# A change to a kernel

A Trainium2 kernel in Tile. Each change is traced through the code before it is run; then its result is given, and at the end why.

## The inputs

From the reference program:

~~~python
kernel_name = 'mk_flamingo_gated_d4_seqx_r8_a0c88b'
~~~

The reference program's inputs, by name, type and shape:

~~~text
x: float32 [8, 256, 128]
ctx_1024: float32 [8, 256, 128]
g_xattn: float32 [4]
g_ffn: float32 [4]
L0_xattn_random_features: float32 [8, 32]
L0_ffn_W_qkv: float32 [128, 384]
L0_ffn_b_qkv: float32 [384]
L0_ffn_W_gate: float32 [128, 8]
L0_ffn_b_gate: float32 [8]
L0_ffn_W_experts: float32 [8, 128, 128]
L0_ffn_b_experts: float32 [8, 128]
L1_xattn_Wq: float32 [128, 512]
L1_xattn_Wkv: float32 [128, 1024]
L1_xattn_Wout: float32 [512, 128]
L1_xattn_bout: float32 [128]
L1_ffn_w_router: float32 [128, 8]
L1_ffn_fc1_w: float32 [8, 128, 256]
L1_ffn_fc2_w: float32 [8, 128, 128]
L1_ffn_gate_w: float32 [128, 256]
L1_ffn_up_w: float32 [128, 256]
L1_ffn_down_w: float32 [256, 128]
L2_xattn_Wq: float32 [128, 128]
L2_xattn_bq: float32 [128]
L2_xattn_Wk: float32 [128, 128]
L2_xattn_bk: float32 [128]
L2_xattn_Wv: float32 [128, 128]
L2_xattn_bv: float32 [128]
L2_xattn_Wo: float32 [128, 128]
L2_xattn_bo: float32 [128]
L2_ffn_shared_w1: float32 [128, 512]
L2_ffn_shared_b1: float32 [512]
L2_ffn_shared_w2: float32 [512, 128]
L2_ffn_shared_b2: float32 [128]
L2_ffn_router_w: float32 [128, 8]
L2_ffn_router_b: float32 [8]
L2_ffn_exp_w1: float32 [8, 128, 512]
L2_ffn_exp_b1: float32 [8, 512]
L2_ffn_exp_w2: float32 [8, 512, 128]
L2_ffn_exp_b2: float32 [8, 128]
L3_xattn_Wq: float32 [128, 128]
L3_xattn_bq: float32 [128]
L3_xattn_Wk: float32 [128, 128]
L3_xattn_bk: float32 [128]
L3_xattn_Wv: float32 [128, 128]
L3_xattn_bv: float32 [128]
L3_xattn_Wo: float32 [128, 128]
L3_xattn_bo: float32 [128]
L3_ffn_sim_matrix: float32 [128, 16]
L3_ffn_gates: float32 [16]
L3_ffn_q_proj: float32 [16, 128, 128]
L3_ffn_k_proj: float32 [16, 128, 128]
L3_ffn_v_proj: float32 [16, 128, 128]
L3_ffn_o_proj: float32 [16, 128, 128]
~~~

## The kernel

This version passes the check below.

~~~python
import math
from contextlib import ExitStack
import concourse.bass as bass
import concourse.tile as tile
from concourse import bass_isa, mybir
from concourse.masks import make_identity
from concourse._compat import with_exitstack
F32 = mybir.dt.float32
U32 = mybir.dt.uint32
AF = mybir.ActivationFunctionType
ALU = mybir.AluOpType
AX = mybir.AxisListType
P = 128
D = 128
B = 8
S = 256
NG = 4
NT = 4
W = NT * P
LN_EPS = 1e-5
LOWEST = -3.4028234663852886e38
PSUM = bass.MemoryType.PSUM
@with_exitstack
def gated_blocks_kernel(ctx: ExitStack, tc: tile.TileContext, a, out, sublayers=8):
    nc = tc.nc
    ctx.enter_context(nc.allow_non_contiguous_dma(reason="small biases"))
    const = ctx.enter_context(tc.tile_pool(name="const", bufs=1))
    wts = ctx.enter_context(tc.tile_pool(name="wts", bufs=1))
    act = ctx.enter_context(tc.tile_pool(name="act", bufs=2))
    small = ctx.enter_context(tc.tile_pool(name="small", bufs=4))
    psum = ctx.enter_context(tc.tile_pool(name="psum", bufs=2, space=PSUM))
    def cst(shape, name, dt=F32):
        return const.tile(shape, dt, tag=name, name=name)
    def wt(shape, name, tag=None):
        return wts.tile(shape, F32, tag=tag or name, name=name)
    def ps(tag):
        return psum.tile([P, 512], F32, tag=f"ps_{tag}", name=f"ps_{tag}")
    def load(dst, src):
        nc.sync.dma_start(out=dst, in_=src)
    xs = []
    for g in range(NG):
        xg = cst([P, NT, D], f"x{g}")
        load(xg, a["x"].flatten_outer_dims()[g * W : (g + 1) * W, :].rearrange("(t p) d -> p t d", p=P))
        xs.append(xg)
    def big():
        return wts.tile([P, 8192], F32, tag="big", name="big")
    big0 = big()
    ctx_tok = big0[:, 0:2048].rearrange("p (n d) -> p n d", d=D)
    ctx_sq = big0[:, 2048:4096]
    for g in range(NG):
        load(
            ctx_tok[:, g * NT : (g + 1) * NT, :],
            a["ctx_1024"].flatten_outer_dims()[g * W : (g + 1) * W, :].rearrange("(t p) d -> p t d", p=P),
        )
    ident = cst([P, P], "ident")
    make_identity(nc, ident)
    ones_row = cst([1, P], "ones_row")
    nc.gpsimd.memset(ones_row, 1.0)
    ones_sq = cst([P, P], "ones_sq")
    nc.gpsimd.memset(ones_sq, 1.0)
    neg_half = cst([P, 16], "neg_half")
    nc.gpsimd.memset(neg_half, -0.5)
    keep = cst([P, P], "keep")
    nc.gpsimd.affine_select(
        out=keep, in_=ones_sq, pattern=[[1, P]], compare_op=ALU.is_ge, fill=0.0, base=0, channel_multiplier=-1
    )
    hmask = cst([P, 16], "hmask")
    nc.gpsimd.affine_select(
        out=hmask, in_=ones_sq[:, 0:16], pattern=[[-8, 16]], compare_op=ALU.is_ge, fill=0.0, base=0, channel_multiplier=1
    )
    nc.gpsimd.affine_select(
        out=hmask, in_=hmask, pattern=[[8, 16]], compare_op=ALU.is_ge, fill=0.0, base=7, channel_multiplier=-1
    )
    bmask = cst([P, 4, 9], "bmask")
    nc.gpsimd.affine_select(
        out=bmask.rearrange("p j d -> p (j d)"), in_=ones_sq[:, 0:36], pattern=[[-32, 4], [0, 9]],
        compare_op=ALU.is_ge, fill=0.0, base=0, channel_multiplier=1,
    )
    nc.gpsimd.affine_select(
        out=bmask.rearrange("p j d -> p (j d)"), in_=bmask.rearrange("p j d -> p (j d)"), pattern=[[32, 4], [0, 9]],
        compare_op=ALU.is_ge, fill=0.0, base=31, channel_multiplier=-1,
    )
    iota_i = cst([P, 16], "iota_i", mybir.dt.int32)
    nc.gpsimd.iota(iota_i, pattern=[[1, 16]], base=0, channel_multiplier=0)
    iota = cst([P, 16], "iota")
    nc.gpsimd.tensor_copy(iota, iota_i)
    tgx = cst([P, 4], "tgx")
    tgf = cst([P, 4], "tgf")
    for t, n in ((tgx, "g_xattn"), (tgf, "g_ffn")):
        raw = small.tile([P, 4], F32, tag="graw", name="graw", bufs=2)
        load(raw, a[n].partition_broadcast(P))
        nc.scalar.activation(t, raw, AF.Tanh)
    def staged(src, rows, cols):
        t = act.tile([P, 384], F32, tag="stage", name="stage")
        load(t[0:rows, 0:cols], src)
        return t[0:rows, 0:cols]
    def padded(name, tag):
        t = wt([P, 16, 32], name, tag)
        nc.gpsimd.memset(t, 0.0)
        return t
    def padded_bias(src, name):
        t = wt([P, 4], name)
        nc.gpsimd.memset(t, 0.0)
        for r in range(4):
            load(t[32 * r : 32 * r + 8, :], src.rearrange("(c r d) -> r d c", r=4, d=8)[r])
        return t
    def bcast(src, name, n):
        t = wt([P, n], name)
        load(t, src.partition_broadcast(P))
        return t
    def row(src, name):
        t = wt([1, src.shape[0]], name)
        load(t, src.unsqueeze(0))
        return t
    dm_scale = 128.0 ** (-0.25)
    rf = wt([P, 32], "rf")
    for h in range(16):
        load(rf[8 * h : 8 * h + 8, :], a["L0_xattn_random_features"])
    nc.vector.tensor_scalar_mul(rf, rf, dm_scale)
    bd = wt([P, 16, 32], "bd")
    nc.gpsimd.tensor_tensor(
        bd, hmask.unsqueeze(2).to_broadcast([P, 16, 32]), rf.unsqueeze(1).to_broadcast([P, 16, 32]), ALU.mult
    )
    hmask_n = wt([P, 16], "hmask_n")
    nc.vector.tensor_scalar_mul(hmask_n, hmask, -0.5 * dm_scale * dm_scale)
    bdh = wt([P, 16, 32], "bdh")
    nc.vector.tensor_copy(bdh, hmask_n.unsqueeze(2).to_broadcast([P, 16, 32]))
    bdf = bd.rearrange("p h m -> p (h m)")
    bdhf = bdh.rearrange("p h m -> p (h m)")
    def head_weights(wq, bq, wk, bk, wv, bv, n, tags):
        r = {}
        for w, b, k in ((wq, bq, "q"), (wk, bk, "k")):
            r["w" + k] = padded(f"w{k}{n}", tags[k])
            nc.gpsimd.tensor_copy(r["w" + k][:, :, 0:8], w.rearrange("p (h d) -> p h d", d=8))
            r["b" + k] = padded_bias(b, f"b{k}{n}")
        r["wv"] = wt([P, D], f"wv{n}")
        nc.gpsimd.tensor_copy(r["wv"], wv)
        r["bv"] = bcast(bv, f"bv{n}", D)
        return r
    def transposed(src):
        st = staged(src, P, D)
        pt = ps("m")
        nc.tensor.transpose(pt[:, 0:P], st, ident)
        t = act.tile([P, 384], F32, tag="stage", name="stage_t")
        nc.vector.tensor_copy(t[:, 0:P], pt[:, 0:P])
        return t[:, 0:P]
    def head_weights_t(pre, n, tags):
        r = {}
        for k in ("q", "k"):
            w = transposed(a[f"{pre}_W{k}"])
            r["w" + k] = padded(f"w{k}{n}", tags[k])
            nc.gpsimd.tensor_copy(r["w" + k][:, :, 0:8], w.rearrange("p (h d) -> p h d", d=8))
            r["b" + k] = padded_bias(a[f"{pre}_b{k}"], f"b{k}{n}")
        for k in ("v", "o"):
            r["w" + k] = wt([P, D], f"w{k}{n}")
            nc.gpsimd.tensor_copy(r["w" + k], transposed(a[f"{pre}_W{k}"]))
        r["bv"] = bcast(a[f"{pre}_bv"], f"bv{n}", D)
        r["bo"] = row(a[f"{pre}_bo"], f"bo{n}")
        return r
    def layer_norm(g):
        xg = xs[g]
        st = small.tile([P, NT, 6], F32, tag="st", name="st", bufs=2)
        mv = small.tile([P, NT, 2], F32, tag="mv", name="mv", bufs=2)
        for t in range(NT):
            nc.vector.bn_stats(st[:, t, :], xg[:, t, :])
            nc.vector.bn_aggr(mv[:, t, :], st[:, t, :])
        ve = small.tile([P, NT], F32, tag="ve", name="ve")
        nc.vector.tensor_scalar_add(ve, mv[:, :, 1], LN_EPS)
        rstd = small.tile([P, NT], F32, tag="rstd", name="rstd")
        nc.gpsimd.tensor_tensor(rstd, ve, neg_half[:, 0:NT], ALU.pow)
        xn = act.tile([P, NT, D], F32, tag="xn", name="xn")
        pt = ps("m")
        for t in range(NT):
            nc.vector.tensor_scalar(
                xn[:, t, :], xg[:, t, :], mv[:, t, 0:1], rstd[:, t : t + 1], ALU.subtract, ALU.mult
            )
            nc.tensor.transpose(pt[:, t * P : (t + 1) * P], xn[:, t, :], ident)
        xnT = act.tile([P, W], F32, tag="xnT", name="xnT")
        nc.scalar.copy(xnT, pt)
        return xn, xnT
    def add_gated(g, t, src, gate):
        nc.vector.scalar_tensor_tensor(xs[g][:, t, :], src, gate, xs[g][:, t, :], ALU.mult, ALU.add)
    def heads_T(w, src, bias, scale, tag):
        dst = act.tile([P, 4, W], F32, tag=tag, name=tag)
        wf = w.rearrange("p h d -> p (h d)") if len(w.shape) == 3 else w
        for c in range(4):
            pp = ps("m")
            nc.tensor.matmul(pp, lhsT=wf[:, c * P : (c + 1) * P], rhs=src, start=True, stop=True)
            if bias is not None:
                nc.vector.tensor_scalar(dst[:, c, :], pp, bias[:, c : c + 1], scale, ALU.add, ALU.mult)
            elif scale != 1.0:
                nc.scalar.mul(dst[:, c, :], pp, scale)
            else:
                nc.scalar.copy(dst[:, c, :], pp)
        return dst
    def values16(w, srcT, bias):
        va = act.tile([P, 2, 16, 9], F32, tag="va", name="va")
        nc.gpsimd.memset(va[:, :, :, 8:9], 1.0)
        pp = ps("m")
        for t in range(2):
            nc.tensor.matmul(
                pp[:, t * P : (t + 1) * P], lhsT=srcT[:, t * P : (t + 1) * P], rhs=w, start=True, stop=True
            )
        for t in range(2):
            nc.vector.tensor_tensor(
                va[:, t, :, 0:8],
                pp[:, t * P : (t + 1) * P].rearrange("p (h d) -> p h d", d=8),
                bias.rearrange("p (h d) -> p h d", d=8),
                ALU.add,
            )
        return va
    def softmax_pair(sp, rounds):
        e = act.tile([P, 2, S], F32, tag="e", name="e", bufs=3)
        if not rounds:
            nm = small.tile([P, 2], F32, tag="nm", name="nm")
            nc.vector.tensor_reduce(nm, sp, AX.X, ALU.max, negate=True)
            for j in range(2):
                nc.scalar.activation(e[:, j, :], sp[:, j, :], AF.Exp, bias=nm[:, j : j + 1])
            return e
        s = act.tile([P, 2, S], F32, tag="s", name="s", bufs=2)
        nc.scalar.copy(s, sp)
        wk = act.tile([P, 2, S], F32, tag="wk", name="wk", bufs=2)
        nm = small.tile([P, 2], F32, tag="nm", name="nm")
        for j in range(2):
            for i in range(rounds):
                src = s if i == 0 else wk
                m8 = small.tile([P, 8], F32, tag="m8", name="m8")
                nc.vector.max(m8, src[:, j, :])
                if i == 0:
                    nc.gpsimd.tensor_scalar_mul(nm[:, j : j + 1], m8[:, 0:1], -1.0)
                    nc.scalar.activation(e[:, j, :], s[:, j, :], AF.Exp, bias=nm[:, j : j + 1])
                nc.vector.match_replace(wk[:, j, :], m8, src[:, j, :], LOWEST)
            nc.vector.scalar_tensor_tensor(
                e[:, j, :], wk[:, j, :], LOWEST, e[:, j, :], ALU.is_equal, ALU.mult
            )
        return e
    def transposed_pair(e, on_act):
        pt = ps("t").rearrange("p (j n q) -> p j n q", j=2, n=2)
        for j in range(2):
            for n in range(2):
                nc.tensor.transpose(pt[:, j, n, :], e[:, j, n * P : (n + 1) * P], ident)
        eT = act.tile([P, 2, 2, P], F32, tag="eT", name="eT", bufs=3)
        if on_act:
            nc.scalar.copy(eT, pt)
        else:
            nc.vector.tensor_copy(eT, pt)
        return eT
    def in_stages(items, *stages):
        held = {}
        n = len(items)
        for i in range(n + len(stages) - 1):
            for k, stage in enumerate(stages):
                if 0 <= i - k < n:
                    held[i - k] = stage(items[i - k], held.get(i - k))
            held.pop(i - len(stages) + 1, None)
    def attention(prepare, done, rows, dh, rounds):
        R = P // rows
        n_o = 4 * R if 4 * R * (dh + 1) <= 512 else 2 * R
        ready = {}
        live = {}
        def scores(it, _):
            g, bb, qc, cp, r = it
            if g not in ready:
                ready[g] = prepare(g)
            qT, kT, _ = ready[g]
            q0 = (2 * bb + qc) * P
            k0 = 2 * bb * P
            sp = ps("s").rearrange("p (j k) -> p j k", j=2)
            for j in range(2):
                nc.tensor.matmul(
                    sp[:, j, :],
                    lhsT=qT[r * rows : (r + 1) * rows, 2 * cp + j, q0 : q0 + P],
                    rhs=kT[r * rows : (r + 1) * rows, 2 * cp + j, k0 : k0 + S],
                    start=True,
                    stop=True,
                )
            return softmax_pair(sp, rounds)
        def turn(it, e):
            return transposed_pair(e, on_act=bool(rounds))
        def weigh(it, eT):
            g, bb, qc, cp, r = it
            va = ready[g][2][bb]
            if r == 0 and (cp == 0 or n_o < 4 * R):
                live["o"] = ps("o")
            if r == 0 and cp == 0:
                live["o_sb"] = act.tile([P, 4 * R, dh], F32, tag="o_sb", name="o_sb")
            o, o_sb = live["o"], live["o_sb"]
            for j in range(2):
                h = (2 * cp + j) * R + r
                ho = h % n_o
                for n in range(2):
                    nc.tensor.matmul(
                        o[:, ho * (dh + 1) : (ho + 1) * (dh + 1)],
                        lhsT=eT[:, j, n, :],
                        rhs=va[:, n, h, :],
                        start=(n == 0),
                        stop=(n == 1),
                    )
            if r == R - 1 and (cp == 1 or n_o < 4 * R):
                h0 = 0 if n_o == 4 * R else cp * n_o
                ov = o[:, 0 : n_o * (dh + 1)].rearrange("p (h d) -> p h d", d=dh + 1)
                rec = small.tile([P, 16], F32, tag="rec", name="rec")
                nc.vector.reciprocal(rec[:, 0:n_o], ov[:, :, dh])
                nc.vector.tensor_tensor(
                    o_sb[:, h0 : h0 + n_o, :],
                    ov[:, :, 0:dh],
                    rec[:, 0:n_o].unsqueeze(2).to_broadcast([P, n_o, dh]),
                    ALU.mult,
                )
                if cp == 1:
                    done(g, 2 * bb + qc, o_sb.rearrange("p h d -> p (h d)"))
        items = [
            (g, bb, qc, cp, r)
            for g in range(NG) for bb in range(2) for qc in range(2) for cp in range(2) for r in range(R)
        ]
        in_stages(items, scores, turn, weigh)
    def top2(lg, E):
        m8 = small.tile([P, NT, 8], F32, tag="r_m8", name="r_m8", bufs=2)
        ix = small.tile([P, NT, 8], U32, tag="r_ix", name="r_ix", bufs=2)
        for t in range(NT):
            nc.vector.max(m8[:, t, :], lg[:, t, :])
            nc.vector.max_index(ix[:, t, :], m8[:, t, :], lg[:, t, :])
        fx = small.tile([P, NT, 2], F32, tag="r_fx", name="r_fx", bufs=2)
        nc.vector.tensor_copy(fx, ix[:, :, 0:2])
        io = iota[:, 0:E].unsqueeze(1).to_broadcast([P, NT, E])
        one = small.tile([P, NT, E], F32, tag="r_one", name="r_one", bufs=2)
        sel = small.tile([P, NT, E], F32, tag="r_sel", name="r_sel", bufs=2)
        for k, t in ((0, one), (1, sel)):
            nc.vector.tensor_tensor(t, io, fx[:, :, k : k + 1].to_broadcast([P, NT, E]), ALU.is_equal)
        nc.vector.tensor_tensor(sel, sel, one, ALU.add)
        return sel, m8
    def per_token(v, E):
        return v.unsqueeze(2).to_broadcast([P, NT, E])
    def rt(name, E):
        return small.tile([P, NT, E], F32, tag=name, name=name, bufs=2)
    def router_logits(xnT, w, E):
        pl = ps("m")[:, 0 : NT * E].rearrange("p (t e) -> p t e", e=E)
        for t in range(NT):
            nc.tensor.matmul(pl[:, t, :], lhsT=xnT[:, t * P : (t + 1) * P], rhs=w, start=True, stop=True)
        return pl
    def exp_shifted(lg, mx, E):
        d = rt("r_d", E)
        nc.vector.tensor_tensor(d, lg, per_token(mx, E), ALU.subtract)
        ex = rt("r_ex", E)
        nc.scalar.activation(ex, d, AF.Exp)
        return ex
    def over_sum(ex, E, eps=0.0, of=None):
        sm = small.tile([P, NT], F32, tag="r_sm", name="r_sm", bufs=2)
        nc.vector.tensor_reduce(sm, ex if of is None else of, AX.X, ALU.add)
        if eps:
            nc.vector.tensor_scalar_add(sm, sm, eps)
        rc = small.tile([P, NT], F32, tag="r_rc", name="r_rc", bufs=2)
        nc.vector.reciprocal(rc, sm)
        w = rt("r_w", E)
        nc.vector.tensor_tensor(w, ex, per_token(rc, E), ALU.mult)
        return w
    def softmax_experts(lg, E):
        mx = small.tile([P, NT], F32, tag="r_mx", name="r_mx", bufs=2)
        nc.vector.tensor_reduce(mx, lg, AX.X, ALU.max)
        return over_sum(exp_shifted(lg, mx, E), E)
    def rows_of(w, E):
        pt = ps("m")
        for t in range(NT):
            nc.tensor.matmul(pt[0:E, t * P : (t + 1) * P], lhsT=w[:, t, :], rhs=ident, start=True, stop=True)
        wT = act.tile([16, W], F32, tag="wT", name="wT")
        nc.scalar.copy(wT[0:E, :], pt[0:E, :])
        return wT[0:E, :]
    def scaled_T(src, w, E):
        dst = act.tile([P, 16, P], F32, tag="xe", name="xe")
        for e0 in range(0, E, 4):
            dg = act.tile([P, 4, P], F32, tag="dg", name="dg", bufs=3)
            nc.gpsimd.tensor_tensor(
                dg,
                ident.unsqueeze(1).to_broadcast([P, 4, P]),
                w[:, e0 : e0 + 4].unsqueeze(2).to_broadcast([P, 4, P]),
                ALU.mult,
            )
            pp = ps("s")
            nc.tensor.matmul(pp, lhsT=src, rhs=dg.rearrange("p e t -> p (e t)"), start=True, stop=True)
            ev = dst[:, e0 : e0 + 4, :].rearrange("p e t -> p (e t)")
            if e0 % 8:
                nc.vector.tensor_copy(ev, pp)
            else:
                nc.scalar.copy(ev, pp)
        return dst
    def out_proj(g, t, o_sb, chunks, w, bias, gate):
        pt = ps("t")
        for c in range(chunks):
            nc.tensor.transpose(pt[:, c * P : (c + 1) * P], o_sb[:, c * P : (c + 1) * P], ident)
        oT = act.tile([P, 512], F32, tag="oT", name="oT")
        nc.scalar.copy(oT[:, 0 : chunks * P], pt[:, 0 : chunks * P])
        po = ps("m")
        for c in range(chunks):
            nc.tensor.matmul(
                po[:, 0:D], lhsT=oT[:, c * P : (c + 1) * P], rhs=w[:, c, :], start=(c == 0), stop=False
            )
        nc.tensor.matmul(po[:, 0:D], lhsT=ones_row, rhs=bias, start=False, stop=True)
        add_gated(g, t, po[:, 0:D], gate)
    ctxT = cst([P, NG * W], "ctxT")
    hk = ps("o")
    for g in range(NG):
        pt = ps("t")
        for t in range(NT):
            nc.tensor.transpose(pt[:, t * P : (t + 1) * P], ctx_tok[:, g * NT + t, :], ident)
        sl = slice(g * W, (g + 1) * W)
        nc.vector.tensor_copy(ctxT[:, sl], pt)
        nc.scalar.activation(ctx_sq[:, sl], ctxT[:, sl], AF.Square)
        for t in range(NT):
            n = g * NT + t
            nc.tensor.matmul(
                hk[:, n * 16 : (n + 1) * 16], lhsT=ctx_sq[:, n * P : (n + 1) * P], rhs=hmask_n, start=True, stop=True
            )
    k_top = cst([P, 1], "k_top")
    nc.vector.tensor_reduce(k_top, hk[:, 0:256], AX.X, ALU.max)
    k_stab = cst([P, 1], "k_stab")
    nc.gpsimd.partition_all_reduce(k_stab, k_top, P, bass_isa.ReduceOp.max)
    nk_stab = cst([P, 1], "nk_stab")
    nc.vector.tensor_scalar_mul(nk_stab, k_stab, -1.0)
    K_EPS = 1e-4
    NC2 = 1.0 / 32.0
    def features(g):
        xn, xnT = layer_norm(g)
        sl = slice(g * W, (g + 1) * W)
        qf = act.tile([P, 4, W], F32, tag="qT", name="qf")
        kf = act.tile([P, 4, W], F32, tag="kT", name="kf")
        for c in range(4):
            cs = slice(c * P, (c + 1) * P)
            pq = ps("m")
            nc.tensor.matmul(pq, lhsT=bdf[:, cs], rhs=xnT, start=True, stop=True)
            nc.scalar.activation(qf[:, c, :], pq, AF.Exp)
            pk = ps("t")
            nc.tensor.matmul(pk, lhsT=bdf[:, cs], rhs=ctxT[:, sl], start=True, stop=False)
            nc.tensor.matmul(pk, lhsT=bdhf[:, cs], rhs=ctx_sq[:, sl], start=False, stop=True)
            nc.scalar.activation(kf[:, c, :], pk, AF.Exp, bias=nk_stab)
            nc.gpsimd.tensor_scalar(qf[:, c, :], qf[:, c, :], K_EPS, NC2, ALU.add, ALU.mult)
            nc.gpsimd.tensor_scalar(kf[:, c, :], kf[:, c, :], K_EPS, 1.0, ALU.add, ALU.mult)
        batches = []
        for bb in range(2):
            n0 = g * NT + 2 * bb
            va = act.tile([P, 2, 16, 9], F32, tag="va", name="va0")
            nc.gpsimd.memset(va[:, :, :, 8:9], 1.0)
            for t in range(2):
                nc.gpsimd.tensor_copy(
                    va[:, t, :, 0:8], ctx_tok[:, n0 + t, :].rearrange("p (h d) -> p h d", d=8)
                )
            pk = ps("m")
            ts = slice(n0 * P, (n0 + 1) * P)
            nc.tensor.matmul(pk, lhsT=ctxT[:, ts], rhs=bdf, start=True, stop=False)
            nc.tensor.matmul(pk, lhsT=ctx_sq[:, ts], rhs=bdhf, start=False, stop=True)
            kt = act.tile([P, 512], F32, tag="e", name="kt", bufs=3)
            nc.scalar.activation(kt, pk, AF.Exp, bias=nk_stab)
            nc.vector.tensor_scalar_add(kt, kt, K_EPS)
            pst = ps("t")
            for c in range(4):
                nc.tensor.matmul(
                    pst[:, c * 36 : (c + 1) * 36],
                    lhsT=kt[:, c * P : (c + 1) * P],
                    rhs=va[:, 0, 4 * c : 4 * c + 4, :].rearrange("p h d -> p (h d)"),
                    start=True,
                    stop=True,
                )
            state = act.tile([P, 4, 36], F32, tag="state", name="state")
            nc.vector.tensor_tensor(
                state,
                pst[:, 0:144].rearrange("p (c d) -> p c d", c=4),
                bmask.rearrange("p j d -> p (j d)").unsqueeze(1).to_broadcast([P, 4, 36]),
                ALU.mult,
            )
            batches.append((va, state))
        return qf, kf, batches
    feats = {}
    live0 = {}
    def masked_products(it, _):
        g, bb, qc, r = it
        if g not in feats:
            feats[g] = features(g)
        qf, kf, _ = feats[g]
        rs = slice(32 * r, 32 * r + 32)
        t = 2 * bb + qc
        tk = slice(t * P, (t + 1) * P)
        pa = ps("s").rearrange("p (c q) -> p c q", c=4)
        for c in range(4):
            nc.tensor.matmul(pa[:, c, :], lhsT=kf[rs, c, tk], rhs=qf[rs, c, tk], start=True, stop=True)
        at = act.tile([P, 4, P], F32, tag="eT", name="at", bufs=3)
        nc.vector.tensor_tensor(at, pa, keep.unsqueeze(1).to_broadcast([P, 4, P]), ALU.mult)
        return at
    def linear_out(it, at):
        g, bb, qc, r = it
        qf, _, batches = feats[g]
        va, state = batches[bb]
        t = 2 * bb + qc
        if r == 0:
            live0["o"] = ps("o")
        o = live0["o"]
        for c in range(4):
            h = 4 * c + r
            oh = o[:, h * 9 : (h + 1) * 9]
            if qc == 1:
                nc.tensor.matmul(
                    oh,
                    lhsT=qf[:, c, t * P : (t + 1) * P],
                    rhs=state[:, c, r * 9 : (r + 1) * 9],
                    start=True,
                    stop=False,
                )
            nc.tensor.matmul(oh, lhsT=at[:, c, :], rhs=va[:, qc, h, :], start=(qc == 0), stop=True)
        if r < 3:
            return
        ov = o[:, 0:144].rearrange("p (h d) -> p h d", d=9)
        den = small.tile([P, 16], F32, tag="den", name="den")
        nc.vector.tensor_copy(den, ov[:, :, 8])
        ext = small.tile([P, 16], F32, tag="ext", name="ext")
        nc.vector.tensor_single_scalar(ext, den, -1e-6, ALU.is_ge)
        nc.vector.scalar_tensor_tensor(ext, den, 1e-6, ext, ALU.is_le, ALU.mult)
        nc.vector.scalar_tensor_tensor(den, ext, 2e-6, den, ALU.mult, ALU.add)
        rec = small.tile([P, 16], F32, tag="rec", name="rec0")
        nc.vector.reciprocal(rec, den)
        o_sb = act.tile([P, 16, 8], F32, tag="o_sb", name="o_sb0")
        nc.vector.tensor_tensor(o_sb, ov[:, :, 0:8], rec.unsqueeze(2).to_broadcast([P, 16, 8]), ALU.mult)
        add_gated(g, t, o_sb.rearrange("p h d -> p (h d)"), tgx[:, 0:1])
    in_stages(
        [(g, bb, qc, r) for g in range(NG) for bb in range(2) for qc in range(2) for r in range(4)],
        masked_products,
        linear_out,
    )
    INV_SQRT8 = 1.0 / math.sqrt(8.0)
    def block0_ffn():
        wqkv = staged(a["L0_ffn_W_qkv"], P, 384)
        bqkv = a["L0_ffn_b_qkv"]
        hw = head_weights(
            wqkv[:, 0:128], bqkv[0:128], wqkv[:, 128:256], bqkv[128:256], wqkv[:, 256:384], bqkv[256:384], "0",
            {"q": "wq16", "k": "wk16"},
        )
        wg = wt([P, 8], "wg0")
        load(wg, a["L0_ffn_W_gate"])
        bg = bcast(a["L0_ffn_b_gate"], "bg0", 8)
        we = wt([P, 8, D], "we0")
        load(we, a["L0_ffn_W_experts"].rearrange("e d f -> d e f"))
        be = wt([8, D], "be0")
        load(be, a["L0_ffn_b_experts"])
        def prepare(g):
            xn, xnT = layer_norm(g)
            pl = router_logits(xnT, wg, 8)
            lg = rt("r_lg", 8)
            nc.vector.tensor_tensor(lg, pl, bg.unsqueeze(1).to_broadcast([P, NT, 8]), ALU.add)
            gate = softmax_experts(lg, 8)
            sel, _ = top2(gate, 8)
            comb = rt("r_comb", 8)
            nc.vector.tensor_tensor(comb, gate, sel, ALU.mult)
            cT = rows_of(comb, 8)
            for t in range(NT):
                xe = scaled_T(xn[:, t, :], comb[:, t, :], 8)
                po = ps("m")
                for e in range(8):
                    nc.tensor.matmul(po[:, 0:D], lhsT=xe[:, e, :], rhs=we[:, e, :], start=(e == 0), stop=False)
                nc.tensor.matmul(po[:, 0:D], lhsT=cT[:, t * P : (t + 1) * P], rhs=be, start=False, stop=True)
                add_gated(g, t, po[:, 0:D], tgf[:, 0:1])
            qT = heads_T(hw["wq"], xnT, hw["bq"], INV_SQRT8, "qT")
            kT = heads_T(hw["wk"], xnT, hw["bk"], 1.0, "kT")
            return qT, kT, [values16(hw["wv"], xnT[:, bb * S : (bb + 1) * S], hw["bv"]) for bb in range(2)]
        attention(prepare, lambda g, t, o: add_gated(g, t, o, tgf[:, 0:1]), 32, 8, 0)
    def block1_xattn():
        wq = wt([P, 512], "wq1")
        load(wq, a["L1_xattn_Wq"])
        wkv = wt([P, 1024], "wkv1")
        load(wkv, a["L1_xattn_Wkv"])
        wo = wt([P, 4, D], "wo1")
        load(wo, a["L1_xattn_Wout"].rearrange("(c p) d -> p c d", p=P))
        bo = row(a["L1_xattn_bout"], "bo1")
        def prepare(g):
            xn, xnT = layer_norm(g)
            cT = ctxT[:, g * W : (g + 1) * W]
            qT = heads_T(wq, xnT, None, 0.125, "qT")
            kT = heads_T(wkv, cT, None, 1.0, "kT")
            vas = []
            for bb in range(2):
                va = act.tile([P, 2, 8, 65], F32, tag="va", name="va1")
                nc.gpsimd.memset(va[:, :, :, 64:65], 1.0)
                for n in range(2):
                    pv = ps("m")
                    t = 2 * bb + n
                    nc.tensor.matmul(
                        pv, lhsT=cT[:, t * P : (t + 1) * P], rhs=wkv[:, 512:1024], start=True, stop=True
                    )
                    nc.scalar.copy(va[:, n, :, 0:64], pv.rearrange("p (h d) -> p h d", d=64))
                vas.append(va)
            return qT, kT, vas
        attention(prepare, lambda g, t, o: out_proj(g, t, o, 4, wo, bo, tgx[:, 1:2]), 64, 64, 8)
    def block1_ffn():
        wr = wt([P, 8], "wr1")
        load(wr, a["L1_ffn_w_router"])
        fc1 = wt([P, 8, 256], "fc1")
        load(fc1, a["L1_ffn_fc1_w"].rearrange("e h i -> h e i"))
        fc2 = wt([P, 8, D], "fc2")
        load(fc2, a["L1_ffn_fc2_w"].rearrange("e i h -> i e h"))
        gw = wt([P, 256], "gw1")
        load(gw, a["L1_ffn_gate_w"])
        uw = wt([P, 256], "uw1")
        load(uw, a["L1_ffn_up_w"])
        dw = wt([P, 2, D], "dw1")
        load(dw, a["L1_ffn_down_w"].rearrange("(c p) h -> p c h", p=P))
        def glu(xnT, wa, wb):
            pa, pb = ps("s"), ps("t")
            nc.tensor.matmul(pa, lhsT=wa, rhs=xnT, start=True, stop=True)
            nc.tensor.matmul(pb, lhsT=wb, rhs=xnT, start=True, stop=True)
            h = act.tile([P, W], F32, tag="e", name="h1", bufs=3)
            nc.scalar.activation(h, pa, AF.Silu)
            nc.vector.tensor_tensor(h, h, pb, ALU.mult)
            return h
        for g in range(NG):
            xn, xnT = layer_norm(g)
            pl = router_logits(xnT, wr, 8)
            lg = rt("r_lg", 8)
            nc.vector.tensor_copy(lg, pl)
            sel, m8 = top2(lg, 8)
            ex = exp_shifted(lg, m8[:, :, 0], 8)
            nc.vector.tensor_tensor(ex, ex, sel, ALU.mult)
            comb = over_sum(ex, 8)
            ct = rt("r_ct", 8)
            nc.vector.tensor_scalar_mul(ct, comb, tgf[:, 1:2])
            for e in range(9):
                y = ps("o")
                if e < 8:
                    hs = [glu(xnT, fc1[:, e, 0:128], fc1[:, e, 128:256])]
                    ws = [fc2[:, e, :]]
                else:
                    hs = [glu(xnT, gw[:, c * P : (c + 1) * P], uw[:, c * P : (c + 1) * P]) for c in range(2)]
                    ws = [dw[:, c, :] for c in range(2)]
                for t in range(NT):
                    tk = slice(t * P, (t + 1) * P)
                    for c, (h, w) in enumerate(zip(hs, ws)):
                        nc.tensor.matmul(
                            y[:, tk], lhsT=h[:, tk], rhs=w, start=(c == 0), stop=(c == len(hs) - 1)
                        )
                for t in range(NT):
                    gate = ct[:, t, e : e + 1] if e < 8 else tgf[:, 1:2]
                    add_gated(g, t, y[:, t * P : (t + 1) * P], gate)
    def context_attention(n, rounds, tags):
        hw = head_weights_t(f"L{n}_xattn", str(n), tags)
        wo = hw["wo"].unsqueeze(1)
        def prepare(g):
            xn, xnT = layer_norm(g)
            cT = ctxT[:, g * W : (g + 1) * W]
            qT = heads_T(hw["wq"], xnT, hw["bq"], INV_SQRT8, "qT")
            kT = heads_T(hw["wk"], cT, hw["bk"], 1.0, "kT")
            return qT, kT, [values16(hw["wv"], cT[:, bb * S : (bb + 1) * S], hw["bv"]) for bb in range(2)]
        attention(prepare, lambda g, t, o: out_proj(g, t, o, 1, wo, hw["bo"], tgx[:, n : n + 1]), 32, 8, rounds)
    def block2_ffn(wb):
        w1 = wb[:, 0:4096].rearrange("p (e f) -> p e f", e=8)
        w2 = wb[:, 4096:8192].rearrange("p (e c d) -> p e c d", e=8, c=4)
        for e in range(8):
            load(w1[:, e, :], a["L2_ffn_exp_w1"][e])
            load(w2[:, e, :, :], a["L2_ffn_exp_w2"][e].rearrange("(c p) d -> p c d", p=P))
        sw1 = wt([P, 512], "sw1", "wq1")
        load(sw1, a["L2_ffn_shared_w1"])
        sw2 = wt([P, 4, D], "sw2", "wo1")
        load(sw2, a["L2_ffn_shared_w2"].rearrange("(c p) d -> p c d", p=P))
        wr = wt([P, 8], "wr2")
        load(wr, a["L2_ffn_router_w"])
        br = bcast(a["L2_ffn_router_b"], "br2", 8)
        b1r = wt([36, P], "b1r")
        load(b1r[0:32, :], a["L2_ffn_exp_b1"].rearrange("e (c p) -> (e c) p", p=P))
        load(b1r[32:36, :], a["L2_ffn_shared_b1"].rearrange("(c p) -> c p", p=P))
        pt = ps("m")
        nc.tensor.transpose(pt[:, 0:36], b1r, ident[0:36, 0:36])
        b1 = wt([P, 36], "b1")
        nc.vector.tensor_copy(b1, pt[:, 0:36])
        b2 = wt([9, D], "b2")
        load(b2[0:8, :], a["L2_ffn_exp_b2"])
        load(b2[8:9, :], a["L2_ffn_shared_b2"].unsqueeze(0))
        for g in range(NG):
            xn, xnT = layer_norm(g)
            pl = router_logits(xnT, wr, 8)
            lg = rt("r_lg", 8)
            nc.vector.tensor_tensor(lg, pl, br.unsqueeze(1).to_broadcast([P, NT, 8]), ALU.add)
            routing = softmax_experts(lg, 8)
            sel, _ = top2(routing, 8)
            nc.vector.tensor_tensor(sel, sel, routing, ALU.mult)
            comb = rt("r_comb", 9)
            nc.gpsimd.memset(comb[:, :, 8:9], 1.0)
            w = over_sum(sel, 8, eps=1e-9)
            nc.vector.tensor_copy(comb[:, :, 0:8], w)
            cT = rows_of(comb, 9)
            ct = rt("r_ct", 9)
            nc.vector.tensor_scalar_mul(ct, comb, tgf[:, 2:3])
            for e in range(9):
                hT = act.tile([P, 4, W], F32, tag="qT" if e % 2 else "kT", name="hT")
                for c in range(4):
                    pp = ps("s")
                    wc = w1[:, e, c * P : (c + 1) * P] if e < 8 else sw1[:, c * P : (c + 1) * P]
                    nc.tensor.matmul(pp, lhsT=wc, rhs=xnT, start=True, stop=True)
                    nc.scalar.activation(hT[:, c, :], pp, AF.Gelu, bias=b1[:, 4 * e + c : 4 * e + c + 1])
                y = ps("o")
                for t in range(NT):
                    tk = slice(t * P, (t + 1) * P)
                    for c in range(4):
                        nc.tensor.matmul(
                            y[:, tk],
                            lhsT=hT[:, c, tk],
                            rhs=w2[:, e, c, :] if e < 8 else sw2[:, c, :],
                            start=(c == 0),
                            stop=(c == 3 and e < 8),
                        )
                    if e == 8:
                        nc.tensor.matmul(y[:, tk], lhsT=cT[:, tk], rhs=b2, start=False, stop=True)
                for t in range(NT):
                    add_gated(g, t, y[:, t * P : (t + 1) * P], ct[:, t, e : e + 1])
    def block3_ffn(wb):
        E = 16
        wqk = wb[:, 0:4096].rearrange("p (e k h) -> p e k h", e=E, k=2)
        wv = wb[:, 4096:6144].rearrange("p (e h) -> p e h", e=E)
        wo = wb[:, 6144:8192].rearrange("p (e h) -> p e h", e=E)
        for e0 in range(0, E, 4):
            es = slice(e0, e0 + 4)
            load(wqk[:, es, 0, :], a["L3_ffn_q_proj"][es].rearrange("e c h -> c e h"))
            load(wqk[:, es, 1, :], a["L3_ffn_k_proj"][es].rearrange("e c h -> c e h"))
            load(wv[:, es, :], a["L3_ffn_v_proj"][es].rearrange("e c h -> c e h"))
            load(wo[:, es, :], a["L3_ffn_o_proj"][es].rearrange("e h c -> h e c"))
        sim = wt([P, E], "sim")
        load(sim, a["L3_ffn_sim_matrix"])
        sq = wt([P, E], "simsq")
        nc.vector.tensor_tensor(sq, sim, sim, ALU.mult)
        pn = ps("m")
        nc.tensor.matmul(pn[:, 0:E], lhsT=ones_sq, rhs=sq, start=True, stop=True)
        nc.vector.tensor_scalar_max(sq, pn[:, 0:E], 1e-24)
        rn = wt([P, E], "simrn")
        nc.gpsimd.tensor_tensor(rn, sq, neg_half, ALU.pow)
        nc.vector.tensor_tensor(sim, sim, rn, ALU.mult)
        sg = bcast(a["L3_ffn_gates"], "sg", E)
        nc.scalar.activation(sg, sg, AF.Exp, scale=-1.0)
        nc.vector.tensor_scalar_add(sg, sg, 1.0)
        nc.vector.reciprocal(sg, sg)
        for g in range(NG):
            xn, xnT = layer_norm(g)
            ss = small.tile([P, NT], F32, tag="ss", name="ss", bufs=2)
            for t in range(NT):
                junk = act.tile([P, D], F32, tag="junk", name="junk")
                nc.scalar.activation(junk, xn[:, t, :], AF.Square, accum_out=ss[:, t : t + 1])
            nc.vector.tensor_scalar_max(ss, ss, 1e-24)
            xr = small.tile([P, NT], F32, tag="xr", name="xr", bufs=2)
            nc.gpsimd.tensor_tensor(xr, ss, neg_half[:, 0:NT], ALU.pow)
            pl = router_logits(xnT, sim, E)
            lg = rt("r_lg", E)
            nc.vector.tensor_tensor(lg, pl, per_token(xr, E), ALU.mult)
            nc.vector.tensor_tensor(lg, lg, sg.unsqueeze(1).to_broadcast([P, NT, E]), ALU.subtract)
            sel, m8 = top2(lg, E)
            idle = small.tile([P, NT], F32, tag="idle", name="idle", bufs=2)
            nc.vector.tensor_single_scalar(idle, m8[:, :, 0], 0.0, ALU.is_le)
            nc.vector.tensor_tensor(sel, sel, per_token(idle, E), ALU.mult)
            mask = rt("r_comb", E)
            nc.vector.scalar_tensor_tensor(mask, lg, 0.0, sel, ALU.is_gt, ALU.add)
            gm = small.tile([P, NT], F32, tag="gm", name="gm", bufs=2)
            nc.vector.tensor_scalar_max(gm, m8[:, :, 0], 0.0)
            nc.vector.tensor_scalar_max(lg, lg, 0.0)
            ex = exp_shifted(lg, gm, E)
            nc.vector.tensor_tensor(ex, ex, mask, ALU.mult)
            w = over_sum(ex, E)
            qT = act.tile([P, W], F32, tag="qT", name="qT3")
            kT = act.tile([P, W], F32, tag="kT", name="kT3")
            va = act.tile([P, NT, D + 1], F32, tag="va", name="va3")
            nc.gpsimd.memset(va[:, :, D : D + 1], 1.0)
            for t in range(NT):
                tk = slice(t * P, (t + 1) * P)
                xe = scaled_T(xn[:, t, :], w[:, t, :], E)
                pqk = ps("o")
                for e in range(E):
                    nc.tensor.matmul(
                        pqk[:, 0:256],
                        lhsT=xe[:, e, :],
                        rhs=wqk[:, e, :, :].rearrange("p k h -> p (k h)"),
                        start=(e == 0),
                        stop=(e == E - 1),
                    )
                pv = ps("m")
                for e in range(E):
                    nc.tensor.matmul(
                        pv[:, 0:D], lhsT=xe[:, e, :], rhs=wv[:, e, :], start=(e == 0), stop=(e == E - 1)
                    )
                nc.scalar.copy(va[:, t, 0:D], pv[:, 0:D])
                qk = act.tile([P, 256], F32, tag="oT", name="qk")
                nc.vector.tensor_scalar_mul(qk[:, 0:P], pqk[:, 0:P], 1.0 / math.sqrt(D))
                nc.vector.tensor_copy(qk[:, P:256], pqk[:, P:256])
                pt = ps("t")
                for k in range(2):
                    nc.tensor.transpose(pt[:, k * P : (k + 1) * P], qk[:, k * P : (k + 1) * P], ident)
                nc.scalar.copy(qT[:, tk], pt[:, 0:P])
                nc.scalar.copy(kT[:, tk], pt[:, P : 2 * P])
            for bb in range(2):
                k0 = bb * S
                sp = ps("s").rearrange("p (j k) -> p j k", j=2)
                for qc in range(2):
                    q0 = k0 + qc * P
                    nc.tensor.matmul(
                        sp[:, qc, :], lhsT=qT[:, q0 : q0 + P], rhs=kT[:, k0 : k0 + S], start=True, stop=True
                    )
                eT = transposed_pair(softmax_pair(sp, 0), on_act=False)
                o = ps("o")[:, 0 : 2 * (D + 1)].rearrange("p (j d) -> p j d", j=2)
                for qc in range(2):
                    for n in range(2):
                        nc.tensor.matmul(
                            o[:, qc, :], lhsT=eT[:, qc, n, :], rhs=va[:, 2 * bb + n, :], start=(n == 0), stop=(n == 1)
                        )
                rec = small.tile([P, 16], F32, tag="rec", name="rec3")
                nc.vector.reciprocal(rec[:, 0:2], o[:, :, D])
                o_sb = act.tile([P, 2, D], F32, tag="o_sb", name="o_sb4")
                nc.vector.tensor_tensor(
                    o_sb, o[:, :, 0:D], rec[:, 0:2].unsqueeze(2).to_broadcast([P, 2, D]), ALU.mult
                )
                for qc in range(2):
                    t = 2 * bb + qc
                    ze = scaled_T(o_sb[:, qc, :], w[:, t, :], E)
                    po = ps("m")
                    for e in range(E):
                        nc.tensor.matmul(
                            po[:, 0:D], lhsT=ze[:, e, :], rhs=wo[:, e, :], start=(e == 0), stop=(e == E - 1)
                        )
                    add_gated(g, t, po[:, 0:D], tgf[:, 3:4])
    steps = [
        block0_ffn,
        block1_xattn,
        block1_ffn,
        lambda: context_attention(2, 0, {"q": "bd", "k": "bdh"}),
        lambda: block2_ffn(big()),
        lambda: context_attention(3, 4, {"q": "wq16", "k": "wk16"}),
        lambda: block3_ffn(big()),
    ]
    for f in steps[: sublayers - 1]:
        f()
    for g in range(NG):
        load(out.flatten_outer_dims()[g * W : (g + 1) * W, :].rearrange("(t p) d -> p t d", p=P), xs[g])
_INS = [
    "x", "ctx_1024", "g_xattn", "g_ffn", "L0_xattn_random_features",
    "L0_ffn_W_qkv", "L0_ffn_b_qkv", "L0_ffn_W_gate", "L0_ffn_b_gate", "L0_ffn_W_experts", "L0_ffn_b_experts",
    "L1_xattn_Wq", "L1_xattn_Wkv", "L1_xattn_Wout", "L1_xattn_bout",
    "L1_ffn_w_router", "L1_ffn_fc1_w", "L1_ffn_fc2_w", "L1_ffn_gate_w", "L1_ffn_up_w", "L1_ffn_down_w",
    "L2_xattn_Wq", "L2_xattn_bq", "L2_xattn_Wk", "L2_xattn_bk", "L2_xattn_Wv", "L2_xattn_bv", "L2_xattn_Wo", "L2_xattn_bo",
    "L2_ffn_shared_w1", "L2_ffn_shared_b1", "L2_ffn_shared_w2", "L2_ffn_shared_b2", "L2_ffn_router_w", "L2_ffn_router_b",
    "L2_ffn_exp_w1", "L2_ffn_exp_b1", "L2_ffn_exp_w2", "L2_ffn_exp_b2",
    "L3_xattn_Wq", "L3_xattn_bq", "L3_xattn_Wk", "L3_xattn_bk", "L3_xattn_Wv", "L3_xattn_bv", "L3_xattn_Wo", "L3_xattn_bo",
    "L3_ffn_sim_matrix", "L3_ffn_gates", "L3_ffn_q_proj", "L3_ffn_k_proj", "L3_ffn_v_proj", "L3_ffn_o_proj",
]
_OUTS = [((8, 256, 128), "float32")]
def kernel(**inputs):
    import numpy as _np
    import concourse.bacc as _bacc
    import concourse.tile as _tile
    from concourse import mybir as _mybir
    from concourse.bass_utils import run_bass_kernel_spmd as _run
    nc = _bacc.Bacc("TRN2", target_bir_lowering=False, num_devices=1)
    arrays, args = {}, {}
    for name in _INS:
        v = _np.ascontiguousarray(inputs[name])
        arrays[f"in_{name}_dram"] = v
        args[name] = nc.dram_tensor(f"in_{name}_dram", v.shape, _mybir.dt.from_np(v.dtype), kind="ExternalInput").ap()
    shape, dtype = _OUTS[0]
    out = nc.dram_tensor("out_0_dram", shape, _mybir.dt.from_np(_np.dtype(dtype)), kind="ExternalOutput").ap()
    with _tile.TileContext(nc) as tc:
        gated_blocks_kernel(tc, args, out)
    r = _run(nc, [arrays], core_ids=[0])
    return r.results[0]["out_0_dram"]
~~~

## The check

Each version is built for the chip and then run in the instruction-level simulator with its race detector on. The run must end, and the outputs must be finite and agree with the reference within bounds. A version can fail by a data race, a semaphore race, a deadlock, NaN or inf, wrong values, a read of memory that it has not written, or a refusal by the build. The simulator fills memory that was never written with NaN and refuses most reads of bytes that still belong to an earlier tile. Tile gives a tile its slot at its first write; tiles of one tag take their slots in the order in which the code first writes them, while other ready work may be reordered; a deadlock over slots is found when the kernel is built.

## Change 1, to the kernel above

~~~diff
--- before.py
+++ after.py
@@ -34,7 +34,11 @@
     def wt(shape, name, tag=None):
         return wts.tile(shape, F32, tag=tag or name, name=name)
     def ps(tag):
+        if tag in ("s", "t"):
+            return pair()[:, 0:512]
         return psum.tile([P, 512], F32, tag=f"ps_{tag}", name=f"ps_{tag}")
+    def pair():
+        return psum.tile([P, 1024], F32, tag="ps_s", name="ps_s")
     def load(dst, src):
         nc.sync.dma_start(out=dst, in_=src)
     xs = []
@@ -80,6 +84,15 @@
         out=bmask.rearrange("p j d -> p (j d)"), in_=bmask.rearrange("p j d -> p (j d)"), pattern=[[32, 4], [0, 9]],
         compare_op=ALU.is_ge, fill=0.0, base=31, channel_multiplier=-1,
     )
+    aug = cst([P, 1], "aug")
+    aug4 = cst([P, 4], "aug4")
+    nc.gpsimd.affine_select(
+        out=aug4, in_=ones_sq[:, 0:4], pattern=[[-32, 4]], compare_op=ALU.is_equal, fill=0.0, base=-8, channel_multiplier=1
+    )
+    nc.vector.tensor_reduce(aug, aug4, AX.X, ALU.add)
+    nmzs = [cst([P, 2, 4, 4, 32], f"nmz{i}") for i in range(2)]
+    for nmz in nmzs:
+        nc.gpsimd.memset(nmz, 0.0)
     iota_i = cst([P, 16], "iota_i", mybir.dt.int32)
     nc.gpsimd.iota(iota_i, pattern=[[1, 16]], base=0, channel_multiplier=0)
     iota = cst([P, 16], "iota")
@@ -193,8 +206,10 @@
             else:
                 nc.scalar.copy(dst[:, c, :], pp)
         return dst
-    def values16(w, srcT, bias):
-        va = act.tile([P, 2, 16, 9], F32, tag="va", name="va")
+    def values16(w, srcT, bias, width=9):
+        va = act.tile([P, 2, 16, width], F32, tag="va", name="va")
+        if width > 9:
+            nc.gpsimd.memset(va[:, :, :, 8:width], 0.0)
         nc.gpsimd.memset(va[:, :, :, 8:9], 1.0)
         pp = ps("m")
         for t in range(2):
@@ -239,7 +254,7 @@
         for j in range(2):
             for n in range(2):
                 nc.tensor.transpose(pt[:, j, n, :], e[:, j, n * P : (n + 1) * P], ident)
-        eT = act.tile([P, 2, 2, P], F32, tag="eT", name="eT", bufs=3)
+        eT = act.tile([P, 2, 2, P], F32, tag="eT", name="eT", bufs=2)
         if on_act:
             nc.scalar.copy(eT, pt)
         else:
@@ -314,6 +329,86 @@
             for g in range(NG) for bb in range(2) for qc in range(2) for cp in range(2) for r in range(R)
         ]
         in_stages(items, scores, turn, weigh)
+    def attention_T(prepare, done):
+        n_b = 0
+        for g in range(NG):
+            qT, kT, vas = prepare(g)
+            for bb in range(2):
+                k0 = bb * S
+                nmz = nmzs[n_b % 2]
+                n_b += 1
+                for qc in range(2):
+                    q0 = k0 + qc * P
+                    for cp in range(2):
+                        for rp in range(2):
+                            sp = pair().rearrange("p (r c k) -> p r c k", r=2, c=2)
+                            for j in range(2):
+                                for i in range(2):
+                                    rs = slice(32 * (2 * rp + i), 32 * (2 * rp + i) + 32)
+                                    nc.tensor.matmul(
+                                        sp[:, i, j, :],
+                                        lhsT=qT[rs, 2 * cp + j, q0 : q0 + P],
+                                        rhs=kT[rs, 2 * cp + j, k0 : k0 + S],
+                                        start=True,
+                                        stop=True,
+                                    )
+                            nc.vector.tensor_reduce(
+                                nmz[:, qc, 2 * cp : 2 * cp + 2, 2 * rp : 2 * rp + 2, 8].rearrange("p c r -> p r c"),
+                                sp, AX.X, ALU.max, negate=True,
+                            )
+                pt = pair().rearrange("p (c q) -> p c q", c=4)
+                for c in range(4):
+                    for qc in range(2):
+                        nc.tensor.transpose(
+                            pt[:, c, qc * P : (qc + 1) * P], nmz[:, qc, c].rearrange("p r d -> p (r d)"), ident
+                        )
+                nc.vector.tensor_tensor(qT[:, :, k0 : k0 + S], qT[:, :, k0 : k0 + S], pt, ALU.add)
+                oTs = []
+                for cp in range(2):
+                    o = ps("o").rearrange("p (c q) -> p c q", c=2)
+                    for j in range(2):
+                        c = 2 * cp + j
+                        es = []
+                        for rp in range(2):
+                            sp = pair().rearrange("p (r n q) -> p r n q", r=2, n=2)
+                            for n in range(2):
+                                for i in range(2):
+                                    rs = slice(32 * (2 * rp + i), 32 * (2 * rp + i) + 32)
+                                    nc.tensor.matmul(
+                                        sp[:, i, n, :],
+                                        lhsT=kT[rs, c, k0 + n * P : k0 + (n + 1) * P],
+                                        rhs=qT[rs, c, k0 : k0 + S],
+                                        start=True,
+                                        stop=True,
+                                    )
+                            e = act.tile([P, 2, 2, S], F32, tag="e", name="eT2", bufs=3)
+                            nc.scalar.activation(e, sp, AF.Exp)
+                            es.append(e)
+                        for n in range(2):
+                            for r in range(4):
+                                nc.tensor.matmul(
+                                    o[32 * r : 32 * r + 32, j, :],
+                                    lhsT=vas[bb][:, n, 4 * c + r, :],
+                                    rhs=es[r // 2][:, r % 2, n, :],
+                                    start=(n == 0),
+                                    stop=(n == 1),
+                                )
+                    oT = act.tile([P, 2, S], F32, tag="oT", name="oT2")
+                    nc.scalar.copy(oT, o)
+                    oTs.append(oT)
+                for qc in range(2):
+                    pn = ps("m").rearrange("p (c r d) -> p c r d", c=4, r=4)
+                    for c in range(4):
+                        nc.tensor.transpose(
+                            pn[:, c].rearrange("p r d -> p (r d)"), oTs[c // 2][:, c % 2, qc * P : (qc + 1) * P], ident
+                        )
+                    rec = small.tile([P, 4, 4], F32, tag="rec", name="rec")
+                    nc.vector.reciprocal(rec, pn[:, :, :, 8])
+                    o_sb = act.tile([P, 4, 4, 8], F32, tag="o_sb", name="o_sb")
+                    nc.vector.tensor_tensor(
+                        o_sb, pn[:, :, :, 0:8], rec.unsqueeze(3).to_broadcast([P, 4, 4, 8]), ALU.mult
+                    )
+                    done(g, 2 * bb + qc, o_sb.rearrange("p c r d -> p (c r d)"))
     def top2(lg, E):
         m8 = small.tile([P, NT, 8], F32, tag="r_m8", name="r_m8", bufs=2)
         ix = small.tile([P, NT, 8], U32, tag="r_ix", name="r_ix", bufs=2)
@@ -368,7 +463,7 @@
     def scaled_T(src, w, E):
         dst = act.tile([P, 16, P], F32, tag="xe", name="xe")
         for e0 in range(0, E, 4):
-            dg = act.tile([P, 4, P], F32, tag="dg", name="dg", bufs=3)
+            dg = act.tile([P, 4, P], F32, tag="dg", name="dg", bufs=2)
             nc.gpsimd.tensor_tensor(
                 dg,
                 ident.unsqueeze(1).to_broadcast([P, 4, P]),
@@ -481,7 +576,7 @@
         pa = ps("s").rearrange("p (c q) -> p c q", c=4)
         for c in range(4):
             nc.tensor.matmul(pa[:, c, :], lhsT=kf[rs, c, tk], rhs=qf[rs, c, tk], start=True, stop=True)
-        at = act.tile([P, 4, P], F32, tag="eT", name="at", bufs=3)
+        at = act.tile([P, 4, P], F32, tag="eT", name="at", bufs=2)
         nc.vector.tensor_tensor(at, pa, keep.unsqueeze(1).to_broadcast([P, 4, P]), ALU.mult)
         return at
     def linear_out(it, at):
@@ -557,8 +652,9 @@
                 add_gated(g, t, po[:, 0:D], tgf[:, 0:1])
             qT = heads_T(hw["wq"], xnT, hw["bq"], INV_SQRT8, "qT")
             kT = heads_T(hw["wk"], xnT, hw["bk"], 1.0, "kT")
-            return qT, kT, [values16(hw["wv"], xnT[:, bb * S : (bb + 1) * S], hw["bv"]) for bb in range(2)]
-        attention(prepare, lambda g, t, o: add_gated(g, t, o, tgf[:, 0:1]), 32, 8, 0)
+            return qT, kT, [values16(hw["wv"], xnT[:, bb * S : (bb + 1) * S], hw["bv"], 32) for bb in range(2)]
+        nc.vector.tensor_tensor(hw["bk"], hw["bk"], aug.to_broadcast([P, 4]), ALU.add)
+        attention_T(prepare, lambda g, t, o: add_gated(g, t, o, tgf[:, 0:1]))
     def block1_xattn():
         wq = wt([P, 512], "wq1")
         load(wq, a["L1_xattn_Wq"])
@@ -589,9 +685,9 @@
     def block1_ffn():
         wr = wt([P, 8], "wr1")
         load(wr, a["L1_ffn_w_router"])
-        fc1 = wt([P, 8, 256], "fc1")
+        fc1 = big0[:, 4096:6144].rearrange("p (e i) -> p e i", e=8)
         load(fc1, a["L1_ffn_fc1_w"].rearrange("e h i -> h e i"))
-        fc2 = wt([P, 8, D], "fc2")
+        fc2 = big0[:, 6144:7168].rearrange("p (e h) -> p e h", e=8)
         load(fc2, a["L1_ffn_fc2_w"].rearrange("e i h -> i e h"))
         gw = wt([P, 256], "gw1")
         load(gw, a["L1_ffn_gate_w"])
@@ -643,8 +739,15 @@
             cT = ctxT[:, g * W : (g + 1) * W]
             qT = heads_T(hw["wq"], xnT, hw["bq"], INV_SQRT8, "qT")
             kT = heads_T(hw["wk"], cT, hw["bk"], 1.0, "kT")
-            return qT, kT, [values16(hw["wv"], cT[:, bb * S : (bb + 1) * S], hw["bv"]) for bb in range(2)]
-        attention(prepare, lambda g, t, o: out_proj(g, t, o, 1, wo, hw["bo"], tgx[:, n : n + 1]), 32, 8, rounds)
+            width = 9 if rounds else 32
+            return qT, kT, [values16(hw["wv"], cT[:, bb * S : (bb + 1) * S], hw["bv"], width) for bb in range(2)]
+        def done(g, t, o):
+            out_proj(g, t, o, 1, wo, hw["bo"], tgx[:, n : n + 1])
+        if rounds:
+            attention(prepare, done, 32, 8, rounds)
+        else:
+            nc.vector.tensor_tensor(hw["bk"], hw["bk"], aug.to_broadcast([P, 4]), ALU.add)
+            attention_T(prepare, done)
     def block2_ffn(wb):
         w1 = wb[:, 0:4096].rearrange("p (e f) -> p e f", e=8)
         w2 = wb[:, 4096:8192].rearrange("p (e c d) -> p e c d", e=8, c=4)
~~~

### Trace

1. The diff, hunk by hunk.
   - `ps("s")` and `ps("t")` become the first 512 columns of `pair()`, a [P,1024] PSUM tile on tag `ps_s`. Tag `ps_t` disappears.
   - New constants `aug`, `aug4` and two `nmz` tiles, cleared on gpsimd.
   - `values16` gains `width`.
   - `eT`/`at` go from 3 to 2 buffers, and so does `dg`.
   - New `attention_T`: tags `ps_s`, `ps_o`, `ps_m`, `e` (now up to 4 KiB), `oT`, `rec`, `o_sb`.
   - `block0_ffn` and the L2 `context_attention` use it, with `aug` added to `bk`.
   - `fc1`/`fc2` move into `big0[:, 4096:7168]`.

2. PSUM space. `ps_s` is 4096 B, two banks, times 2 buffers = 4 banks. `ps_m` and `ps_o` take 2 banks each. The total is 8 of 8, so it fits exactly.

3. SBUF change per partition, from the passing total.
   - `e` grows 2048 to 4096 B, times 3: +6144. The two `nmz` tiles: +8192. `aug` and `aug4` are tiny.
   - `eT` and `dg` lose one 2048 B slot each: -4096. `fc1` and `fc2`: -8192 - 4096.
   - `va` at 2·16·32·4 = 4096 B stays below `va1`'s 4160 B.
   - The net is about -2 KiB, so space does not grow.

4. Does merging `s` and `t` stall older users? In `attention`, trip i writes scores, then the transposes of item i-1. Each pair is drained by its own copy, which waits on nothing later. `glu` holds exactly two pairs, `pa` and `pb`, and both drain before the next call. `features` and `scaled_T` drain each one at once. Two slots suffice.

5. Is `aug` right? `aug4` keeps 1 where p - 32j - 8 = 0, so after the reduce `aug` is 1 at partitions 8, 40, 72 and 104. `padded_bias` left zeros there, and the padded weight columns 8..31 are zero, so `kT` row 8 of each head is 1. `qT` row 8 is (0+0)·scale = 0. The first score pass is unchanged by this row. The add to `hw["bk"]` is written before `attention_T` calls `prepare`, so the key projections read the new bias.

6. The maxima. `sp[:, i, j, :]` has head row r = 2rp+i and c = 2cp+j. The output view `"p c r -> p r c"` is indexed the same way. The first trip (qc=0, cp=0, rp=0) writes heads c 0..1, r 0..1; the last writes c 2..3, r 2..3. Column 8 is written everywhere and the rest stays zero from the memset. The transposes put -max at partitions 32r+8, and the add takes one PSUM input, [P,4,256] against [P,4,256]. The numbers agree.

7. Do row tiles collide? The index i picks 512 fp32 of the pair, so row tiles 2rp and 2rp+1 write different banks. The Trainium skill's PSUM page forbids two row tiles in one bank at once, and that is kept. A later pair in that slot waits for the reader.

8. The `o` accumulation. Each r writes partitions 32r..32r+31 with M=32, a column tile. The start of j=1 clears bits only in its quadrant, after j=0 there has finished both n. The skill's zero region is bank × quadrant, so no partial sum is lost. `va` columns 9..31 are zero and column 8 is one, so all 32 output rows are defined.

9. `fc1`/`fc2`: columns 4096..7167 of `big0` are loaded before they are read, and do not overlap `ctx_tok` or `ctx_sq`. `big()` for block 2 is called later, after `block1_ffn`'s accesses. Nothing stale is read.

10. Slots of tag `oT`. `act` has `bufs=2`. Inside `attention_T`, `oT = act.tile([P, 2, S], F32, tag="oT", name="oT2")` is made twice per `bb` and both go into `oTs`. Each qc reads both, by `oTs[c // 2]`. Are they both alive when `done` runs for qc=0? Yes: the four transposes of qc=1 still read them.

11. What does `done` allocate? In block 0 it is `add_gated`, with no tile, so four groups go through. In the L2 context attention it is `out_proj`, which has `oT = act.tile([P, 512], F32, tag="oT", name="oT")`, first written by `nc.scalar.copy(oT[:, 0 : chunks * P], ...)`. This is a third `oT` tile with two slots, both held by `oTs`.

12. Could the qc=1 transposes run ahead and release a slot? They write `pn = ps("m")`. The code's `ps_m` first writes after the `oTs` are: `pn` (qc 0), `po` inside `out_proj`, `pn` (qc 1), `po`. A tag's tiles are first written in code order, so `pn` of qc 1 comes after `po` of qc 0. That `po` is first written by the matmul with `lhsT=oT[...]`, which needs the third `oT`.

13. The cycle, for g=0, bb=0:
    - third `oT` waits for release of `oTs[0]`;
    - that release waits for the qc=1 transposes;
    - those write `pn` of qc=1, which waits behind `po` of qc=0;
    - `po` waits for the third `oT`.

    A spare `ps_m` slot does not help, since the block is the tag's order. The old `attention` held no `oT` across `done`, so it had no such ring.

14. Remaining places: `e` needs at most two held tiles of three, and a tile of c+1 waits only on earlier matmuls. `ps_o` holds one tile per cp, drained by the ACT copy. `rec` and `o_sb` are used within one qc. None of these forms a ring.

15. Weighing: the arithmetic, banks and space hold. The one fault is the slot cycle over `oT` and `ps_m` in the L2 cross attention, which does not depend on timing and is met when the schedule is built. The forecast is a deadlock, found at the first batch of that layer.

Verdict before the run: it deadlocks (chance of passing: 5 in 100).

### Result

The version deadlocked.

~~~text
DeadlockException: Deadlock detected!
Tile r_comb_12722 (needed by I-12723, InstMemset from kernel.py::783) is waiting for a slot of tag 'r_comb' (without tag= or offset=, a tile's tag is its name) of pool 'small' (bufs=2); all of that tag's slots are held by r_comb_11938, r_comb_12330.
Tile xn_11414 (needed by I-11416, InstTensorScalarPtr from kernel.py::187) is waiting for a slot of tag 'xn' (without tag= or offset=, a tile's tag is its name) of pool 'act' (bufs=2); all of that tag's slots are held by xn_10534, xn_10974.
Tile big_20237 (needed by I-20238, InstDMACopy from kernel.py::43) is waiting for a slot of tag 'big' (without tag= or offset=, a tile's tag is its name) of pool 'wts' (bufs=1); all of that tag's slots are held by big_11840.
Tile va_10580 (needed by I-10581, InstMemset from kernel.py::212) is waiting for a slot of tag 'va' (without tag= or offset=, a tile's tag is its name) of pool 'act' (bufs=2); all of that tag's slots are held by va_10140, va_10572.
Tile oT_10311 (needed by I-10312, InstTensorCopy from kernel.py::486) is waiting for a slot of tag 'oT' (without tag= or offset=, a tile's tag is its name) of pool 'act' (bufs=2); all of that tag's slots are held by oT2_10251, oT2_10298.
If the tiles on a line above must be live at the same time, raise bufs= for their tag or give some of them another tag.
  line 960, in kernel: with _tile.TileContext(nc) as tc:
~~~

## Trying a fix

Step 13 of the trace found this ring. In the message, `oT_10311`, written by `out_proj`'s `nc.scalar.copy`, is the third tile; `oT2_10251` and `oT2_10298` are the two in `oTs`. The repair moves that pair to the idle two-slot tag `eT`.

~~~diff
--- before.py
+++ after.py
@@ -394,5 +394,5 @@
                                     stop=(n == 1),
                                 )
-                    oT = act.tile([P, 2, S], F32, tag="oT", name="oT2")
+                    oT = act.tile([P, 2, S], F32, tag="eT", name="oT2", bufs=2)
                     nc.scalar.copy(oT, o)
                     oTs.append(oT)
~~~

`out_proj` then has both `oT` slots, so `po` and the second `pn` can proceed. `attention_T` uses `eT` nowhere else; both its slots are 2048 B, exactly the size of `oT2`, so space does not grow. Block 3's cross attention still needs only two live `eT` tiles. The risk is a value or scheduling fault in code after this point, including the merged `ps_s` pairs, which the deadlock kept from running. Chance of passing: 87 in 100.

The patched version passed the check.

The run confirms that the ring is gone: the patched version builds, finishes and agrees with the reference, though it was not run on a chip. Moving the held pair to `eT` cures the fault for the check and adds no slot. It gives up some freedom between layers, since `oT2` and the neighbouring `eT` tiles now wait for each other's slots. Transposing both query chunks before either `done` would be another place to mend by the same rule; that version was not run.

## Why change 1 failed

The deciding rule comes from the statement of the check: tiles of one tag are first written in code order. So a free `ps_m` slot cannot let the qc=1 transposes, which release the held pair, pass the `po` inside `done`. That edge is not printed in the message. Before the change, `attention` held no `oT` tile across `done`, so `out_proj` could always get a slot.

On a chip. The build stops while the instructions are being ordered, so no program exists and nothing reaches a chip.

On a chip. The build stops while the instructions are being ordered, so no program exists and nothing reaches a chip.

The trace in hindsight. The forecast was right, by the real cause. Steps 10 to 13 decided it. The `ps_m` edge rests on the stated tag order, and the placing at g=0, bb=0 is an inference from the tile ids, which leave three later `xn` tiles for the three remaining groups; `va_10140`, older than the stalled pair and still held, fits the `va` of g=0, bb=1.

The sums of steps 2 and 3 hold when recounted: 8 PSUM banks, and -2048 B of SBUF before the small `aug` tiles. The values, row tiles and accumulation of steps 5 to 8 could not be tested by the stopped build. The patched version ran them and passed, with those lines unchanged.

To carry over. When a change keeps tiles of a tag alive across a callback, count them together with the tiles of that tag the callback itself holds at once against `bufs`. If they exceed it, check whether a data dependency or the order of a tag's first writes puts the releasing reads behind the callback.
